# A change to a kernel

A Trainium2 kernel in raw Bass. Each change is traced through the code before it is run; then its result is given, and at the end why.

## The inputs

The reference program's inputs, by name, type and shape:

~~~text
L0_attn_x: float32 [8, 512, 128]
L0_attn_Wq: float32 [128, 128]
L0_attn_bq: float32 [128]
L0_attn_Wk: float32 [128, 128]
L0_attn_bk: float32 [128]
L0_attn_Wv: float32 [128, 128]
L0_attn_bv: float32 [128]
L0_attn_Wo: float32 [128, 128]
L0_attn_bo: float32 [128]
L0_ffn_conv_w: float32 [128, 128, 3]
L0_ffn_conv_b: float32 [128]
L0_ffn_wqkv: float32 [384, 128]
L0_ffn_bqkv: float32 [384]
L0_ffn_wo: float32 [128, 128]
L0_ffn_bo: float32 [128]
L0_ffn_ln1_g: float32 [128]
L0_ffn_ln1_b: float32 [128]
L0_ffn_gate_w: float32 [128, 8]
L0_ffn_gate_b: float32 [8]
L0_ffn_w1: float32 [8, 128, 512]
L0_ffn_b1: float32 [8, 512]
L0_ffn_w2: float32 [8, 512, 128]
L0_ffn_b2: float32 [8, 128]
L0_ffn_ln2_g: float32 [128]
L0_ffn_ln2_b: float32 [128]
~~~

## The kernel

This version passes the check below. Parts that the changes do not touch are left out, as marked.

~~~python
from contextlib import ExitStack
import numpy as np
import concourse.bass as bass
from concourse import mybir
ALU = mybir.AluOpType
ACT = mybir.ActivationFunctionType
AX = mybir.AxisListType
F32 = mybir.dt.float32
F32R = mybir.dt.float32r
B, S, D = 8, 512, 128
H, DH = 16, 8
E, FF = 8, 512
TC = S // 128
FC = FF // 128
G, HG = 4, 4
SEG, DIL = 64, 4
EPS = 1e-5
SCALE = float(DH) ** -0.5
UNITS = 2 * B
Q_HI, Q_LO = (0, 1), (2,)
K_HI, K_LO = (1, 2), (0,)
RUNS = ((Q_HI, Q_LO), (K_HI, K_LO))
PAIRS = H // 2
VC = DH + 1
QUARTER = 32
PRODUCT_ROWS = 3 * DH
MAX_ROW, MAX_ROWS = 94, 4
FREE_ROW = 88
FOR_MAX = ((0, PRODUCT_ROWS), (32, 32 + PRODUCT_ROWS))
FOR_PROBS = ((64, 96), (96, 98 + PRODUCT_ROWS))
DATA_AT = ((0, 32), (64, 98))
LOAD_CHUNKS = (((0, 5), (5, PAIRS)), ((0, 4), (4, PAIRS)))
CHUNK_LOADS = 16 * 2 * 2
TICKS = 64
P2_AT = 24
PV_LAG = 5
EXPERTS_AT = 112
DOWN_LAG = 6
RING = 4
GATE_RING = 4
MID_FIRST = 6
AT = {
    "f_load": -46, "f_stats": -47.5, "f_centre": -44.5, "f_rs": -46.5, "f_norm": -40.5, "f_xT": -36.5,
    "f_xh": -37, "f_xl": -36.5, "f_conv": -28, "f_ch": -28, "f_cl": -28, "f_q": -25.5, "f_q1": -26, "f_q2": -26,
    "f_k": -23, "f_k1": -23, "f_k2": -23, "f_qs": -25, "f_ks": -22, "f_v": -6, "f_vs": -6, "ctx0": 59.5,
    "ctx1": 89, "cT": 90.5, "x1": 93.5, "x1p": 92.5, "x1T": 94.5, "c_stats": 94.5, "c_centre": 95.5, "c_rs": 95,
    "c_norm": 98.5, "xnT": 107.5, "x1h": 109, "x1l": 110.5, "gate": 112, "lg": 111.5, "eg": 112.5, "pr": 114,
    "prT": 118, "prTs": 116.5, "gate_out": 119, "gate_in": 120, "e_load": 180, "e_T": 183.5, "e_t": 183.5,
    "e_stats": 183.5, "e_centre": 183.5, "e_rs": 184.5, "e_zb": 179, "e_norm": 185.5, "e_zg": 187, "e_x": 187,
    "e_store": 187.5, "m_load": 0, "m_stats": 0.5, "m_centre": 4, "m_rs": 3, "m_norm": 4.5, "m_xT": 9,
    "m_xh": 9, "m_xl": 10, "m_q": 11.5, "m_mq": 11.5, "m_k": 14, "m_qk": 14, "m_s": 15, "m_sc": 15.5,
    "m_load2": 22, "m_ex": 19.5, "m_sum": 21.5, "m_w": 22.5, "m_v": 26, "m_o": 26, "m_out": 34, "m_t": 34,
    "m_x": 32, "m_store": 37, "nm_split": -5.5,
}
class Unit:
    def __init__(self, number, parity):
        self.n, self.parity = number, parity
    def count(self, per_unit, k):
        return per_unit * self.n + k
def wait(eng, sem, value):
    if isinstance(value, int) and value <= 0:
        return
    eng.wait_ge(sem, value)
def macaron(nc, x, Wq, bq, Wk, bk, Wv, bv, Wo, bo, conv_w, conv_b, wqkv, bqkv, wo, bo2, ln1_g, ln1_b,
            gate_w, gate_b, w1, b1, w2, b2, ln2_g, ln2_b, out):
    with ExitStack() as ctx:
        def sb(name, shape, dt=F32):
            return ctx.enter_context(nc.sbuf_tensor(name, shape, dt))
        def psum(name):
            return ctx.enter_context(nc.psum_tensor(name, [128, 512], F32))
        def sem(name):
            return ctx.enter_context(nc.semaphore(name))
        score1 = ctx.enter_context(nc.psum_tensor("score1", [128, 2, 512], F32))
        score2 = ctx.enter_context(nc.psum_tensor("score2", [128, 2, 512], F32))
        ctx_ps = psum("ctx_ps")
        hid_y = ctx.enter_context(nc.psum_tensor("hid_y", [128, 2, 512], F32))
        hid_ps, y_ps = hid_y[:, 0, :], hid_y[:, 1, :]
        misc = psum("misc")
        w1h, w1l = sb("w1h", [128, E * FF], F32R), sb("w1l", [128, E * FF], F32R)
        w2h, w2l = sb("w2h", [128, E * FC, D], F32R), sb("w2l", [128, E * FC, D], F32R)
# ... lines 81 to 86 left out
        NV = E * FC + 10 + E
        cols = sb("cols", [128, NV])
        (V_CONV, V_BQ, V_BK, V_BV, V_G1, V_B1, V_MBQ, V_MBK, V_MBV) = range(E * FC, E * FC + 9)
        V_B2, V_BO = E * FC + 9, E * FC + 9 + E
# ... lines 91 to 96 left out
        resid = sb("resid", [128, S])
        f_xn = sb("f_xn", [128, S])
# ... lines 99 to 104 left out
        V = [sb(f"V{p}", [128, TC, H // 2, 3 * VC]) for p in range(2)]
# ... lines 106 to 119 left out
        hidh, hidl = sb("hidh", [128, RING, S], F32R), sb("hidl", [128, RING, S], F32R)
        gate_b128 = sb("gate_b128", [128, GATE_RING, S])
        gated = sb("gated", [128, S])
        yacc = [sb(f"yacc{p}", [128, S]) for p in range(2)]
        zn = x1n
        m_xn = sb("m_xn", [128, S])
        mxh, mxl = xh[:, 1:S + 1], xl[:, 1:S + 1]
        mq = rest
        NSG = S // SEG
# ... lines 129 to 139 left out
        dram = [nc.dram_tensor(f"{n}_dram", [3, DH, H, S], F32).ap() for n in ("q_parts", "k_parts")]
        stream = nc.dram_tensor("stream_dram", [B, S, D], F32).ap()
        gate_dram = nc.dram_tensor("gate_dram", [E, S], F32).ap()
        s = {}
        for n in """
            ld_x ld_vec ld_small ld_conv ld_qkv ld_wo ld_mid ld_bc
            zero_v zero_ctx set_wo set_bo fills_in ident_ready held_dve held_sp consts pads_zero
            heads_ready mask_ready g2_half
            set_turned set_cols set_ch set_cl set_qh set_ql set_mh set_ml
# ... lines 149 to 151 left out
            f_xn f_xT f_xh f_xl f_conv f_c f_ch f_cl f_qk f_p1 f_p2 f_v f_vs
            a_s1 a_max a_n1 a_n2 a_nmT a_mr a_m_in a_s2 a_s2_first a_exp a_exp_first a_pv a_ctx a_rden a_norm
            c_cT c_x1 c_x1p c_x1T c_xn c_xnT c_x1h c_x1f c_x1l gate_out
            c_gate f_in e_in e_stored m_in m_in2 m_stored c_lg c_gmax c_lg2 c_eg c_gsum c_ginv c_pr c_prT c_prTs
            h_mm h_hi h_hi_cast h_full h_lo h_lo_alone y_mm y_gated y_acc
            e_T e_t e_zn e_zg e_zb e_x
            m_xn m_xT m_xh m_xl m_q m_mq m_k m_qk m_s m_max m_sc m_ex m_sum m_inv m_wt m_w m_v m_o m_out m_t
            m_x
        """.split():
            assert n not in s, n
            s[n] = sem(n)
        def col(k):
            return cols[:, k:k + 1]
        def chunk(ap, c):
            return ap[:, c * 128:(c + 1) * 128]
        def rows_of(dram, b):
            at = dram[b:b + 1] if isinstance(b, int) else dram[bass.ds(b, 1)]
            return at.rearrange("a (c p) d -> p (a c) d", p=128)
        def chunks(tile):
            return tile[:].rearrange("p (c d) -> p c d", c=TC)
        s["pack_in"] = [[sem(f"pack_in_{use}{c}") for c in range(2)] for use in ("max", "probs")]
        s["parts_out"] = [sem("q_parts_out"), sem("k_parts_out")]
        s["gate_in"] = [sem(f"gate_in{k}") for k in range(GATE_RING)]
        s["ld_w"] = [sem(f"ld_w{k}") for k in range(GATE_RING)]
        LAST_UNIT = UNITS - 1
        NM_AT = {19 + 16 * g: g for g in range(G)}
        CTX_TURN = {AT["ctx0"]: 0, AT["ctx1"]: 1}
        def misc_use(op, free, per, k, mid=False):
            at, back = AT[op] % TICKS, int(AT[op] // TICKS)
            return at, ("mid", back) if mid else back, free, per, k
        misc_uses = sorted(
            [(at % TICKS, at // TICKS, "a_mr", 4, g + 1) for at, g in NM_AT.items()]
            + [misc_use("x1", "c_x1p", 1, 1), misc_use("x1T", "c_cen", 1, 1), misc_use("xnT", "c_x1f", 1, 1), misc_use("gate", "c_lg", 1, 1),
               misc_use("prT", "c_prTs", 1, 1), misc_use("e_T", "e_t", 1, 1), misc_use("f_xT", "f_xl", 1, 1),
               misc_use("f_conv", "f_cl", 1, 1), misc_use("f_q", "f_p2", 2, 1), misc_use("f_k", "f_p2", 2, 2),
               misc_use("f_v", "f_vs", 1, 1)]
            + [misc_use(op, free, 1, 1, mid=True) for op, free in
# ... lines 189 to 191 left out
        def in_iteration(i0, back):
            if isinstance(back, tuple):
                return MID_FIRST <= i0 - back[1] < MID_FIRST + B
            return 0 <= i0 - back <= LAST_UNIT
        def wait_misc(pe, tick, i, i0):
            before = [(t, b, n, per, k, 0) for t, b, n, per, k in misc_uses if t < tick]
            earlier = [(t, b, n, per, k, 1) for t, b, n, per, k in misc_uses]
            for t, b, n, per, k, ago in reversed(earlier + before):
                if in_iteration(i0 - ago, b):
                    u = i - ago - (MID_FIRST + b[1] if isinstance(b, tuple) else b)
                    wait(pe, s[n], per * u + k)
                    return
        def run(eng, iteration):
            for i in range(-1, UNITS + 2):
                iteration(i, i % 2, i)
        def walk(i, parity, i0, unit_tick, mid_tick=None):
            for t in (h / 2 if h % 2 else h // 2 for h in range(2 * TICKS)):
                for back in (0, -1):
                    if mid_tick and in_iteration(i0, ("mid", back)):
                        mid_tick(t + TICKS * back, Unit(i - back - MID_FIRST, parity), t, i, i0)
                for back in (2, 1, 0, -1):
                    if in_iteration(i0, back):
                        unit_tick(t + TICKS * back, Unit(i - back, (parity - back) % 2), t, i, i0)
        def staged(k):
            return gate_b128[:, k % GATE_RING, :], s["ld_w"][k % GATE_RING], 16 * (k // GATE_RING + 1)
        def split_of(k):
            if k < E:
                return [w[:, k * FF:(k + 1) * FF] for w in (w1h, w1l)]
            return [w[:, (k - E) * FC:(k - E + 1) * FC, :].rearrange("p f d -> p (f d)") for w in (w2h, w2l)]
        FIRST_ALONE = (LAST_UNIT - 1) * E * FC + (2 * TICKS - EXPERTS_AT) // 2
        def alone(u, n):
            return isinstance(u.n, int) and u.n * E * FC + n >= FIRST_ALONE
        EARLY_MAX = 32 + (EXPERTS_AT - TICKS) // 2
        EARLY_EXP = 32 + (EXPERTS_AT - TICKS - P2_AT) // 2
        def banks_for_max(k):
            return hid_y if k < EARLY_MAX and k % 2 else score1
        def hid_bank(u, n):
            return score1[:, 0, :] if alone(u, n) and n % 2 else hid_ps
        def evicted_twice(u, n):
            return alone(u, n) or n % 2 == 0
        def wait_hi(eng, u, n):
            k = u.n * E * FC + n
            if alone(u, n):
                wait(eng, s["h_hi"], FIRST_ALONE // 2 + k - FIRST_ALONE + 1)
            else:
                wait(eng, s["h_hi" if evicted_twice(u, n) else "h_hi_cast"], k // 2 + 1)
        def wait_lo(eng, u, k):
            if alone(u, k - 1):
                wait(eng, s["h_lo_alone"], u.n * E * FC + k - FIRST_ALONE)
            else:
                wait(eng, s["h_lo"], u.count(32, k))
        def by_offset(ap):
            return ap.rearrange("p (n s r) -> p n r s", n=NSG, r=DIL)
        def over_steps(v):
            return v[:].unsqueeze(3).to_broadcast([128, NSG, DIL, SEG // DIL])
        def centre(eng, key, n, dst, src=None):
            mv = ln[key][1]
            wait(eng, s[f"{key}_mv"], n + 1)
            eng.tensor_tensor(chunks(dst), chunks(src or dst), mv[:, :, 0:1].to_broadcast([128, TC, D]), ALU.subtract)\
                .then_inc(s[f"{key}_cen"], 1)
        def normalise(eng, key, n, dst, done):
            rs = ln[key][2]
            wait(eng, s[f"{key}_cen"], n + 1)
            wait(eng, s[f"{key}_rs"], n + 1)
            eng.tensor_tensor(chunks(dst), chunks(dst), rs[:].unsqueeze(2).to_broadcast([128, TC, D]), ALU.mult)\
                .then_inc(s[done], 1)
        def scale_out(eng, u):
            wait(eng, s["e_zn"], u.count(1, 1))
            wait(eng, s["g2_half"], 2)
            eng.tensor_tensor(chunks(zn), chunks(zn), g2_b[:].unsqueeze(1).to_broadcast([128, TC, D]), ALU.mult)\
                .then_inc(s["e_zg"], 1)
        def add_out(eng, u):
            wait(eng, s["e_zg"], u.count(1, 1))
            wait(eng, s["e_zb"], u.count(1, 1))
            eng.tensor_tensor(resid[:], resid[:], zn[:], ALU.add).then_inc(s["e_x"], 1)
        SPLIT_EVERY = TICKS // (2 * E)
        LOADS_AT = {-19: (0, 0, 0), -16: (1, 0, 0), -7: (0, 1, 0), -6: (1, 1, 0),
# ... lines 269 to 271 left out
        def _(sp):
            def load(dst, src, name):
                sp.dma_start(dst, src).then_inc(s[name], 16)
            def row(v):
                return v.rearrange("(a n) -> a n", a=1)
# ... lines 277 to 297 left out
            load(gb_b[:], gate_b.partition_broadcast(128), "ld_bc")
            load(mwo[:], Wo, "ld_small")
            load(gws[:], gate_w, "ld_small")
            load(stream[B // 2:], x[B // 2:], "ld_x")
            sp.wait_ge(s["consts"], 4)
            ones, zeros = gated[0:MAX_ROW + MAX_ROWS - FREE_ROW, :], m_xn[0:MAX_ROW - FREE_ROW, :]
            for dst, src in ((Kp, ones), (Qp, zeros)):
                n = src.shape[0]
                sp.dma_start(dst[FREE_ROW:FREE_ROW + n].bitcast(F32), src.unsqueeze(1).to_broadcast([n, PAIRS, S]))\
                    .then_inc(s["fills_in"], 16)
            def wait_sp(sem, value):
                wait(sp, sem, value)
                sp.sem_inc(s["held_sp"], 1)
            def tick(T, u, t, i, i0):
                for k, at in ((0, AT["f_qs"]), (1, AT["f_ks"])):
                    if T == at:
                        for use in s["pack_in"]:
                            for chunk_in in use:
                                wait_sp(chunk_in, u.count(CHUNK_LOADS, 0))
                        for part, written in enumerate(("f_p1", "f_p2")):
                            wait_sp(s[written], u.count(2, k + 1))
                            for run in RUNS[k][part]:
                                sp.dma_start(dram[k][run].rearrange("d h q -> h d q"),
                                             parts[k][:, part, :].bitcast(F32)).then_inc(s["parts_out"][k], 16)
                if T in LOADS_AT:
                    k, use, chunk = LOADS_AT[T]
                    lo, hi = LOAD_CHUNKS[use][chunk]
                    wait_sp(s["parts_out"][k], u.count(48, 48))
                    wait_sp(s[("a_s1", "a_s2")[use]], (u.n - 1) * 32 + TC * hi)
                    for half, at in enumerate(DATA_AT[use]):
                        sp.dma_start((Qp, Kp)[k][at:at + PRODUCT_ROWS, lo:hi, :].bitcast(F32)
                                     .rearrange("p i q -> p (i q)"),
                                     dram[k][:, :, PAIRS * half + lo:PAIRS * half + hi, :]
                                     .rearrange("a d i q -> (a d) (i q)")).then_inc(s["pack_in"][use][chunk], 16)
                if T - 1 in NM_AT:
                    g = NM_AT[T - 1]
                    wait_sp(s["a_mr"], u.count(4, g + 1))
                    sp.dma_start(Qp[MAX_ROW:MAX_ROW + MAX_ROWS, 2 * g:2 * g + 2, :].bitcast(F32), m_rows[:])\
                        .then_inc(s["a_m_in"], 16)
                if T == AT["gate_out"]:
                    wait_sp(s["c_prTs"], u.count(1, 1))
                    wait_sp(s["y_gated"], u.count(8, 0))
                    sp.dma_start(gate_dram.rearrange("e (c t) -> c e t", c=TC), gateT).then_inc(s["gate_out"], 16)
                for e in range(E):
                    if T == (AT["gate_in"] if e < GATE_RING else EXPERTS_AT + DOWN_LAG + 7 + 8 * (e - GATE_RING)):
                        if e == 0:
                            wait_sp(s["gate_out"], u.count(16, 16))
                            if i0 < 2:
                                sp.wait_ge(s["set_wl"], 2 * E)
                        if e >= GATE_RING:
                            wait_sp(s["y_gated"], u.count(8, e - GATE_RING + 1))
                        sp.dma_start(gate_b128[:, e % GATE_RING, :], gate_dram[e].partition_broadcast(128))\
                            .then_inc(s["gate_in"][e % GATE_RING], 16)
                if T == AT["f_load"] and i0 >= 0:
                    wait_sp(s["f_xT"], u.count(1, 0))
                    if i0 < MID_FIRST:
                        sp.dma_start(chunks(f_xn), rows_of(x, u.n % B)).then_inc(s["f_in"], 16)
                    else:
                        sp.wait_ge(s["ld_x"], 16)
                        wait_sp(s["m_stored"], (u.n - (B - 2)) * 16)
                        sp.dma_start(chunks(f_xn), rows_of(stream, u.n % B)).then_inc(s["f_in"], 16)
                if T == AT["e_load"]:
                    wait_sp(s["e_stored"], u.count(16, 0))
                    if i0 > MID_FIRST:
                        wait_sp(s["m_stored"], ended_mids(i, i0) * 16 + 16)
                    src = rows_of(x, u.n % B) if i0 < MID_FIRST else rows_of(stream, u.n % B)
                    sp.dma_start(chunks(resid), src).then_inc(s["e_in"], 16)
                if T == AT["e_store"]:
                    wait_sp(s["e_x"], u.count(1, 1))
                    sp.dma_start(rows_of(out, u.n % B), chunks(resid)).then_inc(s["e_stored"], 16)
            def ended_mids(i, i0):
                return i - MID_FIRST + 1 if i0 < MID_FIRST + B else B
            def mid(T, b, t, i, i0):
                if T == AT["m_load"]:
                    wait_sp(s["fills_in"], 32)
                    wait_sp(s["e_stored"], (b.n + 1) * 16)
                    wait_sp(s["m_out"], b.count(1, 0))
                    sp.dma_start(chunks(m_xn), rows_of(out, b.n % B)).then_inc(s["m_in"], 16)
                if T == AT["m_load2"]:
                    wait_sp(s["e_stored"], (i - 2) * 16)
                    sp.dma_start(chunks(resid), rows_of(out, b.n % B)).then_inc(s["m_in2"], 16)
                if T == AT["m_store"]:
                    wait_sp(s["m_x"], b.count(1, 1))
                    sp.dma_start(rows_of(stream, b.n % B), chunks(resid)).then_inc(s["m_stored"], 16)
            sp.sem_inc(s["m_stored"], 16)
            run(sp, lambda i, p, i0: walk(i, p, i0, tick, mid))
            sp.wait_ge(s["e_stored"], 16 * UNITS)
        @block.gpsimd
        def _(pool):
            pool.memset(ident[:], 0.0).then_inc(s["ident_ready"], 1)
# ... lines 388 to 391 left out
            pool.memset(eps_t[:], EPS).then_inc(s["consts"], 1)
            pool.memset(gated[0:QUARTER, :], 1.0).then_inc(s["consts"], 1)
            pool.memset(m_xn[0:QUARTER, :], 0.0).then_inc(s["consts"], 1)
            def load_expert(k):
                src = w1[k] if k < E else w2[k - E].rearrange("(f p) d -> p f d", p=128)
                dst, loaded, _ = staged(k)
                if k >= E:
                    dst = dst.rearrange("p (f d) -> p f d", f=FC)
                if k >= GATE_RING:
                    pool.wait_ge(s["set_wl"], k + 1 - GATE_RING)
                pool.dma_start(dst, src).then_inc(loaded, 16)
# ... lines 403 to 416 left out
            def inv_std(key, n):
                _, mv, ve, rs = ln[key]
                wait(pool, s["consts"], 2)
                wait(pool, s[f"{key}_mv"], n + 1)
                pool.tensor_tensor(ve[:], mv[:, :, 1], eps_t[:], ALU.add).then_inc(s[f"{key}_ve"], 1)
                wait(pool, s[f"{key}_ve"], n + 1)
                pool.tensor_tensor(ve[:], ve[:], minus_half[:], ALU.pow).then_inc(s[f"{key}_rs"], 1)
            def tick(T, u, t, i, i0):
                if i0 == 0 and T == t and t % SPLIT_EVERY == 0:
                    k = t // SPLIT_EVERY
                    high, low = split_of(k)
                    pool.wait_ge(s["set_wh"], k + 1)
                    pool.tensor_tensor(low, staged(k)[0], high.bitcast(F32), ALU.subtract).then_inc(s["set_wl"], 1)
                if i0 == 0 and T == t and t % SPLIT_EVERY == 1 and t // SPLIT_EVERY + GATE_RING < 2 * E:
                    load_expert(t // SPLIT_EVERY + GATE_RING)
                if T == AT["f_rs"]:
                    inv_std("f", u.n)
                    if i0 < 0:
                        set_up()
                if T - AT["nm_split"] in NM_AT:
                    g = NM_AT[T - AT["nm_split"]]
                    high, low = nm_parts[:, :, 0, :], nm_parts[:, :, 1, :]
                    wait(pool, s["a_max"], u.count(32, 8 * g + 8))
                    wait(pool, s["a_nmT"], u.count(4, g))
                    pool.tensor_copy(high, negmax[:, g % 2, :, :]).then_inc(s["a_n1"], 1)
                    wait(pool, s["a_n1"], u.count(4, g + 1))
                    pool.tensor_tensor(low, negmax[:, g % 2, :, :], high.bitcast(F32), ALU.subtract)\
                        .then_inc(s["a_n2"], 1)
                if T == AT["f_centre"] and u.n > 0:
                    centre(pool, "f", u.n, f_xn)
                if T == AT["f_norm"] and u.n > 0:
                    normalise(pool, "f", u.n, f_xn, "f_xn")
                if T == AT["c_rs"]:
                    inv_std("c", u.n)
                m = T - EXPERTS_AT - 1
                if 0 <= m < 64 and m % 2 == 0 and not alone(u, m // 2):
                    n = m // 2
                    wait_hi(pool, u, n)
                    wait(pool, s["h_full"], u.count(32, n + 1))
                    wait(pool, s["y_mm"], u.count(32, n + 1 - RING))
                    pool.tensor_tensor(hidl[:, n % RING, :], hid[:, n % 2, :], hidh[:, n % RING, :].bitcast(F32),
                                       ALU.subtract).then_inc(s["h_lo"], 1)
                m = T - EXPERTS_AT - DOWN_LAG - 7
                if 0 <= m < 64 and m % 8 == 0:
                    e = m // 8
                    wait(pool, s["y_gated"], u.count(8, e + 1))
                    wait(pool, s["y_acc"], u.count(8, e))
                    ya = yacc[u.parity]
                    pool.tensor_tensor(ya[:], ya[:], gated[:], ALU.add).then_inc(s["y_acc"], 1)
                if T == AT["e_rs"]:
                    inv_std("e", u.n)
                if T == AT["e_zb"]:
                    wait(pool, s["e_in"], u.count(16, 16))
                    wait(pool, s["g2_half"], 2)
                    pool.tensor_tensor(chunks(resid), chunks(resid), b2_b[:].unsqueeze(1).to_broadcast([128, TC, D]),
                                       ALU.add).then_inc(s["e_zb"], 1)
                if T == AT["e_zg"] and i0 <= LAST_UNIT + 1:
                    scale_out(pool, u)
                if T == AT["e_x"] and i0 <= LAST_UNIT + 1:
                    add_out(pool, u)
            def mid(T, b, t, i, i0):
                if T == AT["m_centre"]:
                    centre(pool, "m", b.n, m_xn)
                if T == AT["m_rs"]:
                    inv_std("m", b.n)
                if T == AT["m_norm"]:
                    normalise(pool, "m", b.n, m_xn, "m_xn")
                if T == AT["m_w"]:
                    wait(pool, s["m_wt"], b.count(1, 1))
                    pool.tensor_tensor(by_offset(m_xn[:]), by_offset(m_xn[:]), over_steps(mwt), ALU.mult)\
                        .then_inc(s["m_w"], 1)
                if T == AT["m_x"]:
                    wait(pool, s["m_t"], b.count(1, 1))
                    wait(pool, s["m_in2"], b.count(16, 16))
                    pool.tensor_tensor(resid[:], resid[:], mq[:], ALU.add).then_inc(s["m_x"], 1)
            run(pool, lambda i, p, i0: walk(i, p, i0, tick, mid))
        @block.scalar
        def _(act):
            def set_up():
                act.wait_ge(s["set_turned"], 1)
                act.activation(cwh[:].rearrange("p j o -> p (j o)"), turned_conv[:, 0:3 * D], ACT.Copy)\
                    .then_inc(s["set_ch"], 1)
                act.wait_ge(s["set_turned"], 2)
                act.activation(qkh[:].rearrange("p j o -> p (j o)"), turned_qkv[:, 0:2 * D], ACT.Copy)\
                    .then_inc(s["set_qh"], 1)
                act.wait_ge(s["set_cols"], 1)
            def tick(T, u, t, i, i0):
# ... lines 504 to 575 left out
                if T == AT["prTs"]:
                    wait(act, s["c_prT"], u.count(1, 1))
                    wait(act, s["gate_out"], u.count(16, 0))
                    wait(act, s["m_x"], min(i - MID_FIRST + 1, B))
                    act.activation(gateT, misc[0:TC * E, 0:128], ACT.Copy).then_inc(s["c_prTs"], 1)
                m = T - EXPERTS_AT
                if 0 <= m < 64 and m % 2 == 0:
                    n = m // 2
                    wait(act, s["h_mm"], u.count(32, n + 1))
                    if evicted_twice(u, n):
                        wait(act, s["y_mm"], u.count(32, n + 1 - RING))
                        act.activation(hidh[:, n % RING, :], hid_bank(u, n)[:], ACT.Relu, bias=col(n))\
                            .then_inc(s["h_hi"], 1)
                    wait_lo(act, u, n - 1)
                    act.activation(hid[:, n % 2, :], hid_bank(u, n), ACT.Relu, bias=col(n))\
                        .then_inc(s["h_full"], 1)
                if T == AT["e_t"]:
                    wait(act, s["e_T"], u.count(1, 1))
                    if i0 < UNITS + 1:
                        wait(act, s["c_xnT"], u.n + 2)
                    act.activation(zn[:], misc[:], ACT.Copy).then_inc(s["e_t"], 1)
            def mid(T, b, t, i, i0):
                if T == AT["m_xh"]:
                    wait(act, s["m_xT"], b.count(1, 1))
                    wait(act, s["f_conv"], b.n + MID_FIRST + 1)
                    act.activation(mxh, misc[:], ACT.Copy).then_inc(s["m_xh"], 1)
                if T == AT["m_mq"]:
                    wait(act, s["m_q"], b.count(1, 1))
                    wait(act, s["gate_out"], 16 * (b.n + MID_FIRST - 1))
                    act.activation(mq[:], misc[:], ACT.Identity, bias=col(V_MBQ)).then_inc(s["m_mq"], 1)
                if T == AT["m_ex"]:
                    wait(act, s["m_sc"], b.count(1, 1))
                    act.activation(m_xn[:], m_xn[:], ACT.Exp, scale=SCALE).then_inc(s["m_ex"], 1)
            def iteration(i, p, i0):
                if i0 == 0:
                    act.wait_ge(s["set_turned"], 4)
                    act.wait_ge(s["set_ml"], 1)
                walk(i, p, i0, tick, mid)
            run(act, iteration)
        @block.vector
        def _(dve):
# ... lines 617 to 636 left out
            def set_up_rest():
                dve.wait_ge(s["set_turned"], 4)
                dve.tensor_copy(woT[:], turned_wo).then_inc(s["set_wo"], 1)
                dve.wait_ge(s["set_mh"], 1)
                dve.tensor_tensor(mwl[:], mws, mwh[:].bitcast(F32), ALU.subtract).then_inc(s["set_ml"], 1)
                dve.wait_ge(s["heads_ready"], 3)
                dve.tensor_reduce(dil_mask[:], heads8[:].rearrange("p (a r d) -> p r a d", r=DIL, d=DH), AX.XY,
                                  ALU.max).then_inc(s["mask_ready"], 1)
                dve.wait_ge(s["ld_bc"], 16 * 4)
            def moments(key, n, src):
                st, mv, _, _ = ln[key]
                for c in range(TC):
                    last = dve.bn_stats(st[:, c, :], src(c))
                last.then_inc(s[f"{key}_bn"], 1)
                wait(dve, s[f"{key}_bn"], n + 1)
                dve.sem_inc(s["held_dve"], 1)
                for c in range(TC):
                    last = dve.bn_aggr(mv[:, c, :], st[:, c, :])
                last.then_inc(s[f"{key}_mv"], 1)
            def tick(T, u, t, i, i0):
# ... lines 657 to 662 left out
                if 0 <= m < 64 and m % 2 == 0 and alone(u, m // 2):
                    n = m // 2
                    wait(dve, s["y_mm"], u.count(32, n + 1 - RING))
                    wait_hi(dve, u, n)
                    wait(dve, s["h_full"], u.count(32, n + 1))
                    dve.tensor_tensor(hidl[:, n % RING, :], hid[:, n % 2, :],
                                      hidh[:, n % RING, :].bitcast(F32), ALU.subtract).then_inc(s["h_lo_alone"], 1)
                m = T - EXPERTS_AT - DOWN_LAG - 6
                if 0 <= m < 64 and m % 8 == 0:
                    e = m // 8
                    wait(dve, s["y_mm"], u.count(32, 4 * e + 4))
                    wait(dve, s["gate_in"][e % GATE_RING], u.count(32, 16 * (e // GATE_RING + 1)))
                    wait(dve, s["y_acc"], u.count(8, e))
                    if i0 < 2:
                        dve.wait_ge(s["fills_in"], 32)
                    dve.scalar_tensor_tensor(out=gated[:], in0=y_ps, scalar=col(V_B2 + e),
                                             in1=gate_b128[:, e % GATE_RING, :], op0=ALU.add, op1=ALU.mult)\
                        .then_inc(s["y_gated"], 1)
                if T == AT["e_stats"]:
                    wait(dve, s["e_t"], u.count(1, 1))
                    moments("e", u.n, lambda c: chunk(zn, c))
                if T == AT["e_centre"]:
                    centre(dve, "e", u.n, zn)
                if T == AT["e_norm"]:
                    normalise(dve, "e", u.n, zn, "e_zn")
                if T == AT["e_zg"] and i0 > LAST_UNIT + 1:
# ... lines 689 to 691 left out
                if T == 0 and u.n == 0:
                    dve.wait_ge(s["set_bo"], 1)
                    dve.tensor_tensor(bo_col[:], col(V_BO), turned_bo, ALU.add).then_inc(s["set_bo"], 1)
                if 0 <= T < 64 and T % 2 == 0:
                    k = T // 2
# ... lines 697 to 744 left out
                    dve.tensor_reduce(gmax[:], lg[:], AX.X, ALU.max).then_inc(s["c_gmax"], 1)
# ... lines 746 to 750 left out
                    dve.tensor_reduce(gsum[:], eg[:], AX.X, ALU.add).then_inc(s["c_gsum"], 1)
# ... lines 752 to 781 left out
                            set_up_rest()
            def mid(T, b, t, i, i0):
                if T == AT["m_stats"]:
                    wait(dve, s["m_in"], b.count(16, 16))
                    moments("m", b.n, lambda c: chunk(m_xn, c))
                if T == AT["m_xl"]:
                    wait(dve, s["m_xh"], b.count(1, 1))
                    dve.tensor_tensor(mxl, misc[:], mxh.bitcast(F32), ALU.subtract).then_inc(s["m_xl"], 1)
                if T == AT["m_qk"]:
                    wait(dve, s["m_k"], b.count(1, 1))
                    wait(dve, s["m_mq"], b.count(1, 1))
                    dve.scalar_tensor_tensor(out=mq[:], in0=misc[:], scalar=col(V_MBK), in1=mq[:],
                                             op0=ALU.add, op1=ALU.mult).then_inc(s["m_qk"], 1)
                if T == AT["m_sc"]:
                    wait(dve, s["m_s"], b.count(1, 1))
                    dve.tensor_reduce(mmax[:], by_offset(misc[:]), AX.X, ALU.max).then_inc(s["m_max"], 1)
                    wait(dve, s["m_max"], b.count(1, 1))
                    dve.tensor_tensor(by_offset(m_xn[:]), by_offset(misc[:]), over_steps(mmax), ALU.subtract)\
                        .then_inc(s["m_sc"], 1)
                if T == AT["m_sum"]:
                    wait(dve, s["m_ex"], b.count(1, 1))
                    dve.tensor_reduce(msum[:], by_offset(m_xn[:]), AX.X, ALU.add).then_inc(s["m_sum"], 1)
                    wait(dve, s["m_sum"], b.count(1, 1))
                    dve.reciprocal(minv[:], msum[:]).then_inc(s["m_inv"], 1)
                    wait(dve, s["m_inv"], b.count(1, 1))
                    wait(dve, s["mask_ready"], 1)
                    dve.tensor_tensor(mwt[:], minv[:], dil_mask[:].unsqueeze(1).to_broadcast([128, NSG, DIL]),
                                      ALU.mult).then_inc(s["m_wt"], 1)
                if T == AT["m_o"]:
                    wait(dve, s["m_v"], b.count(1, 1))
                    wait(dve, s["m_w"], b.count(1, 1))
                    dve.scalar_tensor_tensor(out=m_xn[:], in0=misc[:], scalar=col(V_MBV), in1=m_xn[:],
                                             op0=ALU.add, op1=ALU.mult).then_inc(s["m_o"], 1)
                if T == AT["m_t"]:
                    wait(dve, s["m_out"], b.count(1, 1))
                    dve.tensor_tensor(mq[:].rearrange("p (c d) -> p c d", c=TC),
                                      misc[:].rearrange("p (c d) -> p c d", c=TC),
                                      mbo_b[:].unsqueeze(1).to_broadcast([128, TC, D]), ALU.add)\
                        .then_inc(s["m_t"], 1)
            run(dve, lambda i, p, i0: walk(i, p, i0, tick, mid))
        @block.tensor
        def _(pe):
            def three(dst, hi, lo, rhi, rlo, start=True, stop=True, before_rlo=None):
                pe.matmul(dst, hi, rhi, start=start, stop=False)
                pe.matmul(dst, lo, rhi, start=False, stop=False)
                if before_rlo:
                    wait(pe, *before_rlo)
                return pe.matmul(dst, hi, rlo, start=False, stop=stop)
# ... lines 830 to 843 left out
            def pack_ready(use, n, pair):
                for chunk_in, (first_pair, _) in zip(s["pack_in"][use], LOAD_CHUNKS[use]):
                    if pair == first_pair:
                        wait(pe, chunk_in, (n + 1) * CHUNK_LOADS)
            def ready_for_max(n, k):
                pair, qc = divmod(k, TC)
                if qc == 0:
                    pack_ready(0, n, pair)
                at = 32 * n + k
                wait(pe, s["a_max"], at - 1 if at < EARLY_MAX else at)
            def scores_for_max(n, k):
                pair, qc = divmod(k, TC)
                for half, (first, end) in enumerate(FOR_MAX):
                    last = pe.matmul(banks_for_max(32 * n + k)[:, half, :],
                                     Qp[first:end, pair, qc * 128:(qc + 1) * 128],
                                     Kp[first:end, pair, :], start=True, stop=True)
                last.then_inc(s["a_s1"], 1)
            def ready_for_probs(n, k):
                g, (kc, j) = k // 8, divmod(k % 8, 2)
                if kc == 0:
                    pack_ready(1, n, 2 * g + j)
                if k % 8 == 0:
                    wait(pe, s["a_m_in"], (n * G + g + 1) * 16)
                if 32 * n + k >= EARLY_EXP:
                    wait(pe, s["a_exp"], 32 * n + k)
            def scores_for_probs(n, k):
                g, (kc, j) = k // 8, divmod(k % 8, 2)
                early = 32 * n + k < EARLY_EXP
                for half, (first, end) in enumerate(FOR_PROBS):
                    if early:
                        wait(pe, s[("a_exp_first", "a_exp")[half]], 32 * n + k)
                    last = pe.matmul(score2[:, half, :], Kp[first:end, 2 * g + j, kc * 128:(kc + 1) * 128],
                                     Qp[first:end, 2 * g + j, :], start=True, stop=True)
                    if early and half == 0:
                        last.then_inc(s["a_s2_first"], 1)
                last.then_inc(s["a_s2"], 1)
            pe.wait_ge(s["ident_ready"], 2)
            def tick(T, u, t, i, i0):
# ... lines 882 to 986 left out
                if 0 <= m < 64 and m % 2 == 0:
# ... lines 988 to 993 left out
                    if alone(u, n) and not alone(u, n - 1):
                        wait(pe, s["a_max"], 32 * UNITS)
                    wait(pe, s["h_full"], u.count(32, n - 1 if alone(u, n - 1) else n))
                    w = slice(n * 128, (n + 1) * 128)
                    three(hid_bank(u, n), w1h[:, w], w1l[:, w], x1h[:], x1l[:],
                          before_rlo=(s["c_x1l"], u.count(1, 1)) if n == 0 else None).then_inc(s["h_mm"], 1)
                m = T - EXPERTS_AT - DOWN_LAG
                if 0 <= m < 64 and m % 2 == 0:
                    n = m // 2
                    e, f = divmod(n, FC)
                    wait_lo(pe, u, n + 1)
                    if f == 0:
                        wait(pe, s["y_gated"], u.count(8, e))
                        if i0 < 2:
                            wait(pe, s["set_wl"], 2 * E)
                    three(y_ps, w2h[:, n, :], w2l[:, n, :], hidh[:, n % RING, :], hidl[:, n % RING, :],
                          start=(f == 0), stop=(f == FC - 1)).then_inc(s["y_mm"], 1)
            def mid(T, b, t, i, i0):
                if T == AT["m_xT"]:
                    wait_misc(pe, t, i, i0)
                    wait(pe, s["m_xn"], b.count(1, 1))
                    for c in range(TC):
                        last = pe.transpose(chunk(misc, c), chunk(m_xn, c), ident[:])
                    last.then_inc(s["m_xT"], 1)
                for k, at, done in ((0, AT["m_q"], "m_q"), (1, AT["m_k"], "m_k"), (2, AT["m_v"], "m_v")):
                    if T == at:
                        wait_misc(pe, t, i, i0)
                        wait(pe, s["m_xl"], b.count(1, 1))
                        three(misc[:], mwh[:, k, :], mwl[:, k, :], mxh, mxl).then_inc(s[done], 1)
                if T == AT["m_s"]:
                    wait_misc(pe, t, i, i0)
                    wait(pe, s["m_qk"], b.count(1, 1))
                    pe.matmul(misc[:], heads8[:], mq[:], start=True, stop=True).then_inc(s["m_s"], 1)
                if T == AT["m_out"]:
                    wait_misc(pe, t, i, i0)
                    wait(pe, s["m_o"], b.count(1, 1))
                    for c in range(TC):
                        last = pe.matmul(chunk(misc, c), chunk(m_xn, c), mwo[:], start=True, stop=True)
                    last.then_inc(s["m_out"], 1)
            run(pe, lambda i, p, i0: walk(i, p, i0, tick, mid))
_INS = ["L0_attn_x", "L0_attn_Wq", "L0_attn_bq", "L0_attn_Wk", "L0_attn_bk", "L0_attn_Wv", "L0_attn_bv",
# ... lines 1035 to 1037 left out
def kernel(**inputs):
    import concourse.bacc as bacc
    from concourse.bass_utils import run_bass_kernel_spmd
    nc = bacc.Bacc("TRN2", target_bir_lowering=False, num_devices=1)
    arrays, args = {}, []
    for name in _INS:
        a = np.ascontiguousarray(inputs[name])
        arrays[f"in_{name}"] = a
        args.append(nc.dram_tensor(f"in_{name}", a.shape, mybir.dt.from_np(a.dtype), kind="ExternalInput").ap())
    args.append(nc.dram_tensor("out", (B, S, D), F32, kind="ExternalOutput").ap())
    macaron(nc, *args)
    return run_bass_kernel_spmd(nc, [arrays], core_ids=[0]).results[0]["out"]
~~~

## The check

Each version is built for the chip and then run in the instruction-level simulator with its race detector on. The run must end, and the outputs must be finite and agree with the reference within bounds. A version can fail by a data race, a semaphore race, a deadlock, NaN or inf, wrong values, a read of memory that it has not written, or a refusal by the build. The simulator fills memory that was never written with NaN and refuses most reads of bytes that still belong to an earlier tile.

## Change 1, to the kernel above

~~~diff
--- before.py
+++ after.py
@@ -38,18 +38,18 @@
 DOWN_LAG = 6
 RING = 4
 GATE_RING = 4
-MID_FIRST = 6
+MID_FIRST = 3
 AT = {
     "f_load": -46, "f_stats": -47.5, "f_centre": -44.5, "f_rs": -46.5, "f_norm": -40.5, "f_xT": -36.5,
     "f_xh": -37, "f_xl": -36.5, "f_conv": -28, "f_ch": -28, "f_cl": -28, "f_q": -25.5, "f_q1": -26, "f_q2": -26,
     "f_k": -23, "f_k1": -23, "f_k2": -23, "f_qs": -25, "f_ks": -22, "f_v": -6, "f_vs": -6, "ctx0": 59.5,
     "ctx1": 89, "cT": 90.5, "x1": 93.5, "x1p": 92.5, "x1T": 94.5, "c_stats": 94.5, "c_centre": 95.5, "c_rs": 95,
     "c_norm": 98.5, "xnT": 107.5, "x1h": 109, "x1l": 110.5, "gate": 112, "lg": 111.5, "eg": 112.5, "pr": 114,
-    "prT": 118, "prTs": 116.5, "gate_out": 119, "gate_in": 120, "e_load": 180, "e_T": 183.5, "e_t": 183.5,
+    "prT": 118, "prTs": 116.5, "gate_out": 119, "gate_in": 120, "e_load": 180, "e_T": 183.5,
     "e_stats": 183.5, "e_centre": 183.5, "e_rs": 184.5, "e_zb": 179, "e_norm": 185.5, "e_zg": 187, "e_x": 187,
-    "e_store": 187.5, "m_load": 0, "m_stats": 0.5, "m_centre": 4, "m_rs": 3, "m_norm": 4.5, "m_xT": 9,
+    "e_store": 187.5, "m_stats": 0.5, "m_centre": 4, "m_rs": 3, "m_norm": 4.5, "m_xT": 9,
     "m_xh": 9, "m_xl": 10, "m_q": 11.5, "m_mq": 11.5, "m_k": 14, "m_qk": 14, "m_s": 15, "m_sc": 15.5,
-    "m_load2": 22, "m_ex": 19.5, "m_sum": 21.5, "m_w": 22.5, "m_v": 26, "m_o": 26, "m_out": 34, "m_t": 34,
+    "m_ex": 19.5, "m_sum": 21.5, "m_w": 22.5, "m_v": 26, "m_o": 26, "m_out": 34, "m_t": 34,
     "m_x": 32, "m_store": 37, "nm_split": -5.5,
 }
 class Unit:
@@ -142,7 +142,7 @@
         gate_dram = nc.dram_tensor("gate_dram", [E, S], F32).ap()
         s = {}
         for n in """
-            ld_x ld_vec ld_small ld_conv ld_qkv ld_wo ld_mid ld_bc
+            ld_vec ld_small ld_conv ld_qkv ld_wo ld_mid ld_bc
             zero_v zero_ctx set_wo set_bo fills_in ident_ready held_dve held_sp consts pads_zero
             heads_ready mask_ready g2_half
             set_turned set_cols set_ch set_cl set_qh set_ql set_mh set_ml
@@ -152,9 +152,9 @@
             f_xn f_xT f_xh f_xl f_conv f_c f_ch f_cl f_qk f_p1 f_p2 f_v f_vs
             a_s1 a_max a_n1 a_n2 a_nmT a_mr a_m_in a_s2 a_s2_first a_exp a_exp_first a_pv a_ctx a_rden a_norm
             c_cT c_x1 c_x1p c_x1T c_xn c_xnT c_x1h c_x1f c_x1l gate_out
-            c_gate f_in e_in e_stored m_in m_in2 m_stored c_lg c_gmax c_lg2 c_eg c_gsum c_ginv c_pr c_prT c_prTs
+            c_gate f_in e_in e_stored m_stored c_lg c_gmax c_lg2 c_eg c_gsum c_ginv c_pr c_prT c_prTs
             h_mm h_hi h_hi_cast h_full h_lo h_lo_alone y_mm y_gated y_acc
-            e_T e_t e_zn e_zg e_zb e_x
+            e_T e_zn e_zg e_zb e_x
             m_xn m_xT m_xh m_xl m_q m_mq m_k m_qk m_s m_max m_sc m_ex m_sum m_inv m_wt m_w m_v m_o m_out m_t
             m_x
         """.split():
@@ -182,7 +182,7 @@
         misc_uses = sorted(
             [(at % TICKS, at // TICKS, "a_mr", 4, g + 1) for at, g in NM_AT.items()]
             + [misc_use("x1", "c_x1p", 1, 1), misc_use("x1T", "c_cen", 1, 1), misc_use("xnT", "c_x1f", 1, 1), misc_use("gate", "c_lg", 1, 1),
-               misc_use("prT", "c_prTs", 1, 1), misc_use("e_T", "e_t", 1, 1), misc_use("f_xT", "f_xl", 1, 1),
+               misc_use("prT", "c_prTs", 1, 1), misc_use("e_T", "e_cen", 1, 1), misc_use("f_xT", "f_xl", 1, 1),
                misc_use("f_conv", "f_cl", 1, 1), misc_use("f_q", "f_p2", 2, 1), misc_use("f_k", "f_p2", 2, 2),
                misc_use("f_v", "f_vs", 1, 1)]
             + [misc_use(op, free, 1, 1, mid=True) for op, free in
@@ -227,6 +227,8 @@
             return hid_y if k < EARLY_MAX and k % 2 else score1
         def hid_bank(u, n):
             return score1[:, 0, :] if alone(u, n) and n % 2 else hid_ps
+        def y_bank(u, e):
+            return score1[:, 1, :] if alone(u, e * FC) and e % 2 else y_ps
         def evicted_twice(u, n):
             return alone(u, n) or n % 2 == 0
         def wait_hi(eng, u, n):
@@ -255,6 +257,13 @@
             wait(eng, s[f"{key}_rs"], n + 1)
             eng.tensor_tensor(chunks(dst), chunks(dst), rs[:].unsqueeze(2).to_broadcast([128, TC, D]), ALU.mult)\
                 .then_inc(s[done], 1)
+        def ends(u, e):
+            return u.n == LAST_UNIT and e == E - 1
+        def add_gated(eng, u, e):
+            wait(eng, s["y_gated"], u.count(8, e + 1))
+            wait(eng, s["y_acc"], u.count(8, e))
+            ya = yacc[u.parity]
+            eng.tensor_tensor(ya[:], ya[:], gated[:], ALU.add).then_inc(s["y_acc"], 1)
         def scale_out(eng, u):
             wait(eng, s["e_zn"], u.count(1, 1))
             wait(eng, s["g2_half"], 2)
@@ -298,7 +307,6 @@
             load(gb_b[:], gate_b.partition_broadcast(128), "ld_bc")
             load(mwo[:], Wo, "ld_small")
             load(gws[:], gate_w, "ld_small")
-            load(stream[B // 2:], x[B // 2:], "ld_x")
             sp.wait_ge(s["consts"], 4)
             ones, zeros = gated[0:MAX_ROW + MAX_ROWS - FREE_ROW, :], m_xn[0:MAX_ROW - FREE_ROW, :]
             for dst, src in ((Kp, ones), (Qp, zeros)):
@@ -308,6 +316,8 @@
             def wait_sp(sem, value):
                 wait(sp, sem, value)
                 sp.sem_inc(s["held_sp"], 1)
+            def stream_in(n):
+                return rows_of(x, n) if n < B else rows_of(stream, n - B)
             def tick(T, u, t, i, i0):
                 for k, at in ((0, AT["f_qs"]), (1, AT["f_ks"])):
                     if T == at:
@@ -350,38 +360,21 @@
                             .then_inc(s["gate_in"][e % GATE_RING], 16)
                 if T == AT["f_load"] and i0 >= 0:
                     wait_sp(s["f_xT"], u.count(1, 0))
-                    if i0 < MID_FIRST:
-                        sp.dma_start(chunks(f_xn), rows_of(x, u.n % B)).then_inc(s["f_in"], 16)
-                    else:
-                        sp.wait_ge(s["ld_x"], 16)
-                        wait_sp(s["m_stored"], (u.n - (B - 2)) * 16)
-                        sp.dma_start(chunks(f_xn), rows_of(stream, u.n % B)).then_inc(s["f_in"], 16)
+                    wait_sp(s["m_stored"], (u.n - B + 1) * 16)
+                    sp.dma_start(chunks(f_xn), stream_in(u.n)).then_inc(s["f_in"], 16)
                 if T == AT["e_load"]:
-                    wait_sp(s["e_stored"], u.count(16, 0))
-                    if i0 > MID_FIRST:
-                        wait_sp(s["m_stored"], ended_mids(i, i0) * 16 + 16)
-                    src = rows_of(x, u.n % B) if i0 < MID_FIRST else rows_of(stream, u.n % B)
-                    sp.dma_start(chunks(resid), src).then_inc(s["e_in"], 16)
-                if T == AT["e_store"]:
+                    wait_sp(s["m_stored"], min(u.n, B) * 16)
+                    wait_sp(s["e_stored"], (u.n - B) * 16)
+                    sp.dma_start(chunks(resid), stream_in(u.n)).then_inc(s["e_in"], 16)
+                if T == AT["e_store"] and u.n >= B:
                     wait_sp(s["e_x"], u.count(1, 1))
                     sp.dma_start(rows_of(out, u.n % B), chunks(resid)).then_inc(s["e_stored"], 16)
-            def ended_mids(i, i0):
-                return i - MID_FIRST + 1 if i0 < MID_FIRST + B else B
             def mid(T, b, t, i, i0):
-                if T == AT["m_load"]:
-                    wait_sp(s["fills_in"], 32)
-                    wait_sp(s["e_stored"], (b.n + 1) * 16)
-                    wait_sp(s["m_out"], b.count(1, 0))
-                    sp.dma_start(chunks(m_xn), rows_of(out, b.n % B)).then_inc(s["m_in"], 16)
-                if T == AT["m_load2"]:
-                    wait_sp(s["e_stored"], (i - 2) * 16)
-                    sp.dma_start(chunks(resid), rows_of(out, b.n % B)).then_inc(s["m_in2"], 16)
                 if T == AT["m_store"]:
                     wait_sp(s["m_x"], b.count(1, 1))
                     sp.dma_start(rows_of(stream, b.n % B), chunks(resid)).then_inc(s["m_stored"], 16)
-            sp.sem_inc(s["m_stored"], 16)
             run(sp, lambda i, p, i0: walk(i, p, i0, tick, mid))
-            sp.wait_ge(s["e_stored"], 16 * UNITS)
+            sp.wait_ge(s["e_stored"], 16 * B)
         @block.gpsimd
         def _(pool):
             pool.memset(ident[:], 0.0).then_inc(s["ident_ready"], 1)
@@ -457,12 +450,8 @@
                     pool.tensor_tensor(hidl[:, n % RING, :], hid[:, n % 2, :], hidh[:, n % RING, :].bitcast(F32),
                                        ALU.subtract).then_inc(s["h_lo"], 1)
                 m = T - EXPERTS_AT - DOWN_LAG - 7
-                if 0 <= m < 64 and m % 8 == 0:
-                    e = m // 8
-                    wait(pool, s["y_gated"], u.count(8, e + 1))
-                    wait(pool, s["y_acc"], u.count(8, e))
-                    ya = yacc[u.parity]
-                    pool.tensor_tensor(ya[:], ya[:], gated[:], ALU.add).then_inc(s["y_acc"], 1)
+                if 0 <= m < 64 and m % 8 == 0 and not ends(u, m // 8):
+                    add_gated(pool, u, m // 8)
                 if T == AT["e_rs"]:
                     inv_std("e", u.n)
                 if T == AT["e_zb"]:
@@ -476,7 +465,9 @@
                     add_out(pool, u)
             def mid(T, b, t, i, i0):
                 if T == AT["m_centre"]:
-                    centre(pool, "m", b.n, m_xn)
+                    wait(pool, s["fills_in"], 32)
+                    wait(pool, s["m_out"], b.count(1, 0))
+                    centre(pool, "m", b.n, m_xn, resid)
                 if T == AT["m_rs"]:
                     inv_std("m", b.n)
                 if T == AT["m_norm"]:
@@ -487,7 +478,6 @@
                         .then_inc(s["m_w"], 1)
                 if T == AT["m_x"]:
                     wait(pool, s["m_t"], b.count(1, 1))
-                    wait(pool, s["m_in2"], b.count(16, 16))
                     pool.tensor_tensor(resid[:], resid[:], mq[:], ALU.add).then_inc(s["m_x"], 1)
             run(pool, lambda i, p, i0: walk(i, p, i0, tick, mid))
         @block.scalar
@@ -589,11 +579,6 @@
                     wait_lo(act, u, n - 1)
                     act.activation(hid[:, n % 2, :], hid_bank(u, n), ACT.Relu, bias=col(n))\
                         .then_inc(s["h_full"], 1)
-                if T == AT["e_t"]:
-                    wait(act, s["e_T"], u.count(1, 1))
-                    if i0 < UNITS + 1:
-                        wait(act, s["c_xnT"], u.n + 2)
-                    act.activation(zn[:], misc[:], ACT.Copy).then_inc(s["e_t"], 1)
             def mid(T, b, t, i, i0):
                 if T == AT["m_xh"]:
                     wait(act, s["m_xT"], b.count(1, 1))
@@ -675,14 +660,17 @@
                     wait(dve, s["y_acc"], u.count(8, e))
                     if i0 < 2:
                         dve.wait_ge(s["fills_in"], 32)
-                    dve.scalar_tensor_tensor(out=gated[:], in0=y_ps, scalar=col(V_B2 + e),
+                    dve.scalar_tensor_tensor(out=gated[:], in0=y_bank(u, e), scalar=col(V_B2 + e),
                                              in1=gate_b128[:, e % GATE_RING, :], op0=ALU.add, op1=ALU.mult)\
                         .then_inc(s["y_gated"], 1)
+                    if ends(u, e):
+                        add_gated(dve, u, e)
                 if T == AT["e_stats"]:
-                    wait(dve, s["e_t"], u.count(1, 1))
-                    moments("e", u.n, lambda c: chunk(zn, c))
+                    wait(dve, s["e_T"], u.count(1, 1))
+                    moments("e", u.n, lambda c: chunk(misc, c))
                 if T == AT["e_centre"]:
-                    centre(dve, "e", u.n, zn)
+                    wait(dve, s["c_xnT"], min(u.n + 2, UNITS))
+                    centre(dve, "e", u.n, zn, misc)
                 if T == AT["e_norm"]:
                     normalise(dve, "e", u.n, zn, "e_zn")
                 if T == AT["e_zg"] and i0 > LAST_UNIT + 1:
@@ -782,8 +770,8 @@
                             set_up_rest()
             def mid(T, b, t, i, i0):
                 if T == AT["m_stats"]:
-                    wait(dve, s["m_in"], b.count(16, 16))
-                    moments("m", b.n, lambda c: chunk(m_xn, c))
+                    wait(dve, s["e_x"], b.count(1, 1))
+                    moments("m", b.n, lambda c: chunk(resid, c))
                 if T == AT["m_xl"]:
                     wait(dve, s["m_xh"], b.count(1, 1))
                     dve.tensor_tensor(mxl, misc[:], mxh.bitcast(F32), ALU.subtract).then_inc(s["m_xl"], 1)
@@ -1003,10 +991,10 @@
                     e, f = divmod(n, FC)
                     wait_lo(pe, u, n + 1)
                     if f == 0:
-                        wait(pe, s["y_gated"], u.count(8, e))
+                        wait(pe, s["y_gated"], u.count(8, e - 1 if alone(u, e * FC) else e))
                         if i0 < 2:
                             wait(pe, s["set_wl"], 2 * E)
-                    three(y_ps, w2h[:, n, :], w2l[:, n, :], hidh[:, n % RING, :], hidl[:, n % RING, :],
+                    three(y_bank(u, e), w2h[:, n, :], w2l[:, n, :], hidh[:, n % RING, :], hidl[:, n % RING, :],
                           start=(f == 0), stop=(f == FC - 1)).then_inc(s["y_mm"], 1)
             def mid(T, b, t, i, i0):
                 if T == AT["m_xT"]:
~~~

### Trace

1. The diff, hunk by hunk.
- `MID_FIRST` goes from 6 to 3; `AT` loses `e_t`, `m_load`, `m_load2`.
- Semaphores `ld_x`, `m_in`, `m_in2`, `e_t` go.
- In `misc_uses`, `e_T` is now freed by `e_cen`.
- New `y_bank`: `score1[:, 1, :]` or `y_ps` (`hid_y` bank 1).
- New `ends`, `add_gated` (`yacc`, `gated`, `y_acc`).
- SP: the `stream` preload goes; `f_load`, `e_load`, `e_store` get new sources and counts on `m_stored` and `e_stored`; the mid loads go; the final wait becomes `16 * B`.
- Pool: `add_gated` unless `ends`; `m_centre` reads `resid` and takes two waits; `m_x` loses `m_in2`.
- ACT: the `e_t` copy of `misc` to `zn` goes.
- DVE: the gate product reads `y_bank`; the last `add_gated` moves here; e statistics and centring read `misc`; m statistics read `resid`.
- PE: `y_gated` wait relaxed for alone experts; down projection writes `y_bank`.

2. Does mid b have unit b's result in `resid`? `e_x` has T = 187, so it runs at t = 59 of iteration u+2. Mid b runs in iteration b+3: mid 0 in 3, mid 7 in 10. DVE waits `wait(dve, s["e_x"], b.count(1, 1))`: 1 for mid 0, 4 for mid 3, 8 for mid 7. Pool's `m_centre` waits `m_mv`, which follows that, and reads `resid` in SBUF. `m_xn` is protected by `fills_in` 32 and by `m_out` at b. Closed.

3. Is `resid` overwritten too early? `m_store` of mid b waits `m_x` at b+1, T = 37. `e_load` of unit b+1 is at t = 52 of the same iteration and waits `min(u.n, B) * 16`: 0 for unit 0, 16 for unit 1, 128 for unit 8. Unit 9 waits `e_stored` 16, which is unit 8's store; unit 15 waits 112. The end waits 128 for eight stores. Each `m_stored` DMA is awaited before the next can be issued, so the shared-semaphore warning on DMAs in the Trainium skill (DMA: Bandwidth & Descriptors) does not bite. Closed.

4. Does `f_load` read `stream` after it is written? Unit 8 loads in iteration 7 and waits (8-8+1)*16 = 16; unit 15 waits 128. Units 1 to 7 read `x` with a value of at most 0. Row n-8 is mid n-8's store, so dropping the preload leaves no unwritten row read. Closed by `wait_sp(s["m_stored"], (u.n - B + 1) * 16)`.

5. Counts that use `MID_FIRST`. `m_mq` waits `gate_out` 16*(b+2): unit b+1's gate leaves at t = 55 of iteration b+2. `m_xh` waits `f_conv` at b+4: unit b+3's convolution is at t = 36 of iteration b+2. `prTs` waits `m_x` at i-2, and mid i-3 ran earlier in that iteration. These agree. The `f_xh` code is left out.

6. `misc` and `zn`. PE writes `misc` at `e_T`; DVE waits `e_T` at n+1, takes bn_stats from PSUM, then subtracts with one PSUM input, which is legal. `zn` is `x1n`, still read by PE for unit u+1's `xnT`; `wait(dve, s["c_xnT"], min(u.n + 2, UNITS))` gives 2 for unit 0 and 16 for units 14 and 15. Unit u+1's `xnT` is at t = 43.5, before 55.5 on PE, so no cycle. The next `misc` user waits `e_cen`, raised by the last reader. Closed.

7. `add_gated` on DVE happens only for unit 15, e = 7. It waits `y_gated` 128 and `y_acc` 127, so Pool's last increment has landed, and Pool makes none afterwards. Only one producer is ever pending on `y_acc`. Closed.

8. `y_bank` and `score1`. `FIRST_ALONE` = 14*32 + (128-112)//2 = 456, so alone begins at unit 14, n = 8, which is e = 2. Before its hidden product PE waits `a_max` 32*16 = 512, so all max scores are read before either half of `score1` is reused. Hidden products use half 0, odd experts half 1, separate banks. Closed.

9. Is the relaxed wait right at every expert? It is `u.count(8, e - 1 if alone(u, e * FC) else e)`, which suits two alternating banks.
- Unit 15, e = 0: value 119, so unit 14's e = 6, the previous user of `y_ps`, was read. Good.
- Unit 15, e = 1: value 120, so unit 14's e = 7 was read from `score1` half 1. Good.
- Unit 14, e = 3: value 114; half 1 is fresh. Good.
- Unit 14, e = 2: n = 8, index 456, alone, so the value is 112 + 1 = 113. Its bank is `y_ps`, since e is even. The previous expert e = 1 has n = 4, index 452, not alone, so `y_bank` gives `y_ps` as well. 113 says only that e = 0 was read; e = 1's read raises `y_gated` to 114.
So at the changeover two consecutive experts share one bank while the wait covers only the expert before them.

10. Does another wait order e = 1's read before the write for n = 8? DVE reads e = 1 at T = 124 + 8 = 132, after `y_mm` for n = 7. PE writes n = 8 at T = 118 + 16 = 134.
- `wait_lo(pe, u, 9)` becomes `h_lo_alone` ≥ 448 + 9 - 456 = 1: DVE's subtraction for n = 8. Its tick offset is in a left-out line; with Pool's offset of 1 it is at T = 129, before DVE's read at 132, so it says nothing about that read.
- PE's hidden product n = 11 in the same tick waits `h_full` for n = 9; ACT there waits `wait_lo(act, u, 8)`, which is Pool's `h_lo`.
- `a_max` 512 was met by reads in iteration 15. The only `misc` use by a live unit at t 0 to 6 of iteration 16 is unit 15's from `NM_AT` at t = 3, and its `wait_misc` is for `e_cen` 14, raised in iteration 15, before that read.
- `y_acc` and `gate_in` are not awaited by PE here.
Nothing printed orders them.

11. Effect: PE's matmul with `start=(f == 0)` overwrites `y_ps` while DVE may still read it through `in0=y_bank(u, e)`. The Trainium skill (PSUM) says a TensorE write and a VectorE access to one bank and quadrant at once raise a collision that the hardware does not arbitrate. There is no deadlock, since waits were only loosened.

12. Weighing. Steps 2 to 8 close. Step 9 leaves one unordered pair, at unit 14, expert 2, against expert 1's read. The main doubt is DVE's left-out tick for its alone subtraction: were it after T = 132, its semaphore would imply the read. The forecast is a data race on PSUM bank `y_ps`.

Verdict before the run: it fails with a data race (chance of passing: 17 in 100).

### Result

The version failed with a data race.

~~~text
PsumBankConflict: PSUM bank conflict (core 0): DVE READ(hid_y) and the earlier PE WRITE(hid_y) both use PSUM bank 6, partitions 0-31, and nothing orders them: the earlier instruction is PE instruction #6636 and engine DVE is only synchronized with PE instructions through #6624.
Prior Instruction I-23757 :  PE Matmult out=[dt.float32@hid_y_set+512:[[1024, 128], [1, 512]]] in=[dt.float32r@hidl_set:[[2048, 128], [1, 512]], dt.float32r@w2h_set+1024:[[4096, 128], [1, 128]]] start_tensor_calc=False stop_tensor_calc=False tile_size=(128, 128) tile_position=(0, 0)  update:S[y_mm]++1
Current Instruction I-13621 : DVE TensorScalarPtr wait:S[y_acc]>=113 out=[dt.float32@gated_set:[[512, 128], [1, 512]]] in=[dt.float32@hid_y_set+512:[[1024, 128], [1, 512]], dt.float32@cols_set+42:[[50, 128], [1, 1]], dt.float32@gate_b128_set+512:[[2048, 128], [1, 512]]] op0=AluOpType.add reverse0=False op1=AluOpType.mult reverse1=False apply_transpose=False is_tensor_scalar_addr=False is_scalar_tensor_tensor=True is_tensor_tensor_scan=False negate_second_output=False  update:S[y_gated]++1
~~~

## Trying a fix

Step 9's fault: `cols_set+42`, `gate_b128_set+512` and `y_acc` ≥ 113 mark DVE's unit 14, expert 1 read; `w2h_set+1024` marks PE's matmul for n = 8 of expert 2, #6636. The relaxation needs the previous expert to be alone too, as `h_full`'s wait already does.

~~~diff
--- before.py
+++ after.py
@@ -992,5 +992,5 @@
                     wait_lo(pe, u, n + 1)
                     if f == 0:
-                        wait(pe, s["y_gated"], u.count(8, e - 1 if alone(u, e * FC) else e))
+                        wait(pe, s["y_gated"], u.count(8, e - 1 if alone(u, (e - 1) * FC) else e))
                         if i0 < 2:
                             wait(pe, s["set_wl"], 2 * E)
~~~

Unit 14, expert 2 tests index 452, not alone, so PE waits for 114, raised by expert 1's read. Expert 3 tests 456 and keeps 114; unit 15, expert 0 tests 476 and keeps 119. The stricter wait needs only `y_mm` through n = 7, already issued, so no cycle is visible. The alternation elsewhere is kept. The remaining risk is a second fault hidden behind this one, likely in left-out code touched by the earlier `MID_FIRST`. Chance of passing: 83 in 100.

The patched version passed the check.

The passing run confirms that waiting for expert 1's read removes the conflict; the patched version was not run on a chip. The patch cures the fault and gives up only the unsound overlap at unit 14, expert 2. No second place shows the slip. One correction to the forecast: "needs only `y_mm` through n = 7" is false, since DVE's read also waits on `gate_in` and `y_acc`; these waits precede the patch.

## Why change 1 failed

The deciding rule is the code's: a bank may be rewritten only when its last read is ordered before the write. The original kernel waited `u.count(8, e)` for every expert, which protected its one bank. A chip could be harmed (not run): expert 1's sum can be overwritten, and the Trainium skill's PSUM page says such a TensorE and VectorE overlap raises `PSUM_COLLISION` and gives wrong data.

The trace in hindsight. Step 9 decided it, and its arithmetic holds. Step 10 looked for another ordering, and its `h_lo_alone` value of 1 is also right. Step 11 gives a false reason: it rules out a deadlock because "waits were only loosened", but change 1 also adds waits, such as DVE's wait on `e_x` before the m statistics and the two waits that step 1 lists for `m_centre`. Its conclusion stands, since the patched version keeps those waits and passed. Step 1 is also wrong about `e_store`: that store gains only the guard `u.n >= B`, and its source and its wait on `e_x` are unchanged.

One part rested on a left-out line: the tick of DVE's subtraction for n = 8, placed at T = 129 by analogy with Pool. The result settles the doubt that this left, since the checker found nothing ordering expert 1's read against the write. The trace named no second fault, and none showed.

To carry over. When a single accumulator bank becomes two alternating ones part-way through a run, compute the bank of each use and its predecessor at the changeover. A wait relaxed by one use is sound only if the immediately preceding use is in another bank, or if something else orders that use's read before the write.
